# A change to a kernel

A Trainium2 kernel in raw Bass. Each change is traced through the code before it is run; then its result is given, and at the end why.

## The inputs

From the reference program:

~~~python
kernel_name = 'mk_prb_d4_jaxref_r8_c8f0d7'
~~~

The reference program's inputs, by name, type and shape:

~~~text
L0_attn_hidden_states: float32 [4, 1024, 256]
L0_attn_w_qkv: float32 [768, 256]
L0_attn_b_qkv: float32 [768]
L0_ffn_Wsh_up: float32 [2, 256, 128]
L0_ffn_Wsh_down: float32 [2, 128, 256]
L0_ffn_Wrt_up: float32 [16, 256, 128]
L0_ffn_Wrt_down: float32 [16, 128, 256]
L0_ffn_W_router: float32 [256, 16]
L1_attn_wq: float32 [256, 256]
L1_attn_wk: float32 [256, 256]
L1_attn_wv: float32 [256, 256]
L1_attn_wo: float32 [256, 256]
L1_attn_lq1: float32 [32]
L1_attn_lk1: float32 [32]
L1_attn_lq2: float32 [32]
L1_attn_lk2: float32 [32]
L1_ffn_gate_cp: float32 [2033]
L1_ffn_up_cp: float32 [2033]
L1_ffn_down_cp: float32 [2033]
L2_attn_norm1_w: float32 [256]
L2_attn_norm1_b: float32 [256]
L2_attn_norm2_w: float32 [256]
L2_attn_norm2_b: float32 [256]
L2_attn_time_decay: float32 [256]
L2_attn_time_faaaa: float32 [256]
L2_attn_Wr: float32 [256, 256]
L2_attn_Wk: float32 [256, 256]
L2_attn_Wv: float32 [256, 256]
L2_attn_Wo: float32 [256, 256]
L2_attn_time_mix_r: float32 [1, 1, 256]
L2_attn_time_mix_k: float32 [1, 1, 256]
L2_attn_time_mix_v: float32 [1, 1, 256]
L2_attn_Wcr: float32 [256, 256]
L2_attn_Wck: float32 [256, 768]
L2_attn_Wcv: float32 [768, 256]
L2_attn_cm_mix: float32 [1, 1, 256]
L2_ffn_w_gate_up: float32 [2048, 256]
L2_ffn_w_proj: float32 [256, 1024]
L3_attn_w_qkv: float32 [768, 256]
L3_attn_b_qkv: float32 [768]
L3_attn_w_out: float32 [256, 256]
L3_attn_b_out: float32 [256]
L3_ffn_gate_w: float32 [8, 256]
L3_ffn_w_up: float32 [704, 256]
L3_ffn_w_gate: float32 [704, 256]
L3_ffn_w_down: float32 [256, 704]
L3_ffn_up_A: float32 [8, 16, 256]
L3_ffn_up_B: float32 [8, 704, 16]
L3_ffn_gate_A: float32 [8, 16, 256]
L3_ffn_gate_B: float32 [8, 704, 16]
L3_ffn_down_A: float32 [8, 16, 704]
L3_ffn_down_B: float32 [8, 256, 16]
~~~

## The kernel

This version passes the check below. Parts that the changes do not touch are left out, as marked.

~~~python
import concourse.bass as bass
from concourse import mybir
from contextlib import ExitStack, contextmanager
import numpy as np
F32 = mybir.dt.float32
F16 = mybir.dt.float16
BF16 = mybir.dt.bfloat16
F32R = mybir.dt.float32r
U32 = mybir.dt.uint32
ALU = mybir.AluOpType
ACT = mybir.ActivationFunctionType
AX = mybir.AxisListType
RMAX = bass.bass_isa.ReduceOp.max
RADD = bass.bass_isa.ReduceOp.add
B, S, D = 4, 1024, 256
P = 128
H = P // 2
NT = S // P
KD = D // P
CH = 512
NC = S // CH
TC = CH // P
HD = 16
NM = 16
# ... lines 25 to 28 left out
E_SH, E_RT, F0 = 2, 16, 128
SLOT_TILES = 2 * NT + E_RT
EXPERT = 2 * KD * F0
# ... lines 32 to 36 left out
NSEG = 6
GROUP = 64
ARENA = 49584
QT = 256
# ... lines 41 to 49 stand in the diff
def stage(nc, *names, pool=False):
    with ExitStack() as ctx:
        sems = [ctx.enter_context(nc.semaphore(n)) for n in names]
        with nc.Block(no_gpsimd_drain=not pool) as block:
            yield (block, *sems)
        for s in sems:
            nc.sync.sem_clear(s)
        nc.all_engine_barrier(sem_only=True)
# ... lines 58 to 71 left out
def fetch_next(sp, m, src, batch):
# ... lines 73 to 75 left out
    sp.dma_start(m.x[:, :, :], tiles_of(src)[:, bass.ds(batch * NT + NT, NT), :]).then_inc(m.x_in, 16)
# ... lines 77 to 83 left out
class Arena:
    def __init__(self, tensor, start=0):
        self.tensor, self.at = tensor, start
    def take(self, *dims, dtype=F32):
        n = int(np.prod(dims))
        words = n if dtype in (F32, F32R, U32) else -(-n // 2)
        ap = self.tensor[:, self.at:self.at + words]
        self.at += words
        assert self.at <= self.tensor.shape[1], self.at
        return view(ap if dtype == ap.dtype else ap.bitcast(dtype), *dims)
# ... lines 94 to 161 left out
def load_weights(nc, m, early, early_in, late=(), late_in=None, fetch=None):
# ... lines 163 to 179 left out
class Normalisation:
    SEMAPHORES = ("src_in", "stats", "std_in", "std_done", "rstd_in", "normed", "tile_turned", "pair_stored")
    def __init__(self, m, src, dst, dst_t, sems, fetched=False, bias=None, scale_w=None, scale_b=None, after=None):
        self.m, self.src, self.dst, self.dst_t, self.fetched, self.bias = m, src, dst, dst_t, fetched, bias
        self.scale_w, self.scale_b = scale_w, scale_b
        self.after = after
# ... lines 186 to 192 left out
    def vector(self, dve, weights=None):
        src = self.src
        for t in range(NT):
            if self.after is not None:
                dve.wait_ge(self.after.normed, t + 1)
            if self.fetched and t % 2 == 0:
                dve.wait_ge(self.src_in, t // 2 + 1)
            dve.bn_stats(self.st[:, t, :], src[:, t, :]).then_inc(self.stats, 1)
        for t in range(NT):
            dve.wait_ge(self.stats, t + 1)
            dve.bn_aggr(self.var[:, t, :], self.st[:, t, :]).then_inc(self.std_in, 1)
        dve.wait_ge(self.std_in, NT)
        dve.tensor_scalar(self.veps, self.var[:, :, 1], LN_EPS, None, ALU.add).then_inc(self.std_in, 1)
        dve.wait_ge(self.std_done, 1)
        dve.reciprocal(self.rstd, self.std).then_inc(self.rstd_in, 1)
        dve.wait_ge(self.rstd_in, 1)
        for t in range(NT):
            dve.tensor_scalar(self.dst[:, t, :], src[:, t, :], self.var[:, t, 0:1], self.rstd[:, t:t + 1],
                              ALU.subtract, ALU.mult).then_inc(self.normed, 1)
        if self.bias is not None:
            dve.wait_ge(self.normed, NT)
            dve.wait_ge(*weights)
            dve.tensor_tensor(src[:, :, :], src[:, :, :], self.bias[:, :].unsqueeze(1).broadcast_to([P, NT, D]), ALU.add)
    def tensor(self, pe):
        for t in range(NT):
            pe.wait_ge(self.normed, t + 1)
            for k in range(KD):
                at = (2 * k + t % 2) * P
# ... lines 221 to 223 left out
    def scalar(self, act):
        m = self.m
        if self.fetched:
            act.wait_ge(m.x_in, 16)
            for t in range(0, NT, 2):
                if t % TC == 0:
                    act.wait_ge(m.stored[t // TC], 16)
                act.activation(self.src[:, t:t + 2, :], m.x[:, t:t + 2, :], ACT.Copy).then_inc(self.src_in, 1)
        act.wait_ge(self.std_in, NT + 1)
        act.activation(self.std, self.veps, ACT.Sqrt).then_inc(self.std_done, 1)
        for i in range(NT // 2):
            act.wait_ge(self.turned, 2 * (i + 1))
            cols = slice(2 * i * P, 2 * (i + 1) * P)
            pair = m.ps[:, self.bank + i, :].rearrange("p (k n) -> p k n", k=KD)
            if self.scale_w is None:
                act.activation(self.dst_t[:, :, cols], pair, ACT.Identity).then_inc(self.stored, 1)
            else:
                for k in range(KD):
                    last = act.activation(self.dst_t[:, k, cols], pair[:, k, :], ACT.Identity,
                                          bias=self.scale_b[:, k:k + 1], scale=self.scale_w[:, k:k + 1])
                last.then_inc(self.stored, 1)
# ... lines 245 to 256 left out
def normalise_twice(nc, m, f, scale_w, scale_b):
    n = len(Normalisation.SEMAPHORES)
    seconds = [f"second_{name}" for name in Normalisation.SEMAPHORES]
    with stage(nc, *Normalisation.SEMAPHORES, *seconds, pool=True) as (block, *sems):
        first = Normalisation(m, m.acc, f.xn, m.xn_t, sems[:n], fetched=True)
        second = Normalisation(m, f.xn, f.n, f.h_t[:, :, 1:S + 1], sems[n:], scale_w=scale_w, scale_b=scale_b,
# ... lines 263 to 271 left out
        @block.scalar
        def _(act):
            first.scalar(act)
            second.scalar(act)
# ... lines 276 to 282 stand in the diff
    def sums(t):
        return m.small[:, (t % 2) * gh:(t % 2 + 1) * gh]
    def roots(t):
        return m.small[:, (2 + t % 2) * gh:(3 + t % 2) * gh]
    half = HD // 2
    if isinstance(table, int):
        cos = [m.cos[:, table, t, :].unsqueeze(1).broadcast_to([P, gh, HD]) for t in range(NT)]
        sin = [m.sin[:, table, t, :].unsqueeze(1).broadcast_to([P, gh, HD]) for t in range(NT)]
    else:
# ... lines 292 to 299 stand in the diff
        @block.tensor
        def _(pe):
            def turn(t):
                pe.wait_ge(stacked, 2 * (t + 1))
                if t >= 2:
                    pe.wait_ge(stored, t - 1)
# ... lines 306 to 310 left out
                last.then_inc(turned, 1)
            norm.tensor(pe)
            pe.wait_ge(*weights)
            for t in range(NT):
                if t >= 2:
                    pe.wait_ge(taken, 2 * (t - 1))
# ... lines 317 to 322 stand in the diff
                                         wqkv[:, k, c0:c0 + w], start=(k == 0), stop=(k == KD - 1))
# ... lines 324 to 329 stand in the diff
        def _(dve):
            step = Steps(dve, steps)
            def take(t):
                qk = a.qk[:, t % 3, :]
                v_out = a.v[:, t, :, 0:vd]
                dve.wait_ge(proj, t + 1)
                if t >= 3:
                    dve.wait_ge(stacked, 2 * (t - 2))
                psv = m.ps[:, 2 * (t % 2) + 1, 0:D].rearrange("p (h c) -> p h c", h=heads)
                if bias is not None:
                    dve.tensor_tensor(qk, m.ps[:, 2 * (t % 2), :], bias[:, 0:512], ALU.add).then_inc(taken, 1)
                    dve.tensor_tensor(v_out, psv, bias[:, 512:768].rearrange("p (h c) -> p h c", h=heads),
                                      ALU.add).then_inc(taken, 1)
                else:
                    dve.tensor_copy(qk, m.ps[:, 2 * (t % 2), :]).then_inc(taken, 1)
                    dve.tensor_copy(v_out, psv).then_inc(taken, 1)
            def mean_squares(t):
                ss = sums(t)
                dve.wait_ge(squared, t + 1)
                step(dve.tensor_reduce(ss, a.t1[:, t % 2, :].rearrange("p (h c) -> p h c", c=HD), AX.X, ALU.add))
                dve.tensor_scalar(ss, ss, 1.0 / HD, RMS_EPS, ALU.mult, ALU.add).then_inc(rms_in, 1)
            def rotate(t):
# ... lines 352 to 356 left out
                dve.wait_ge(taken, 2 * t + 1)
                if rms:
                    dve.wait_ge(rms_std, t + 1)
# ... lines 360 to 366 left out
                dve.tensor_tensor(qk, t1, a.t2[:, t % 2, :], ALU.add).then_inc(rotated, 1)
            norm.vector(dve, weights)
            dve.wait_ge(*weights)
            for t in range(NT + lag):
                if t < NT:
                    take(t)
                if 0 <= t - behind < NT:
# ... lines 374 to 379 stand in the diff
                act.wait_ge(turned, t + 1)
                b0 = 4 + 2 * (t % 2)
                act.activation(a.qk_t[:, :, :, t * P:(t + 1) * P].rearrange("p n j c -> p j n c"),
                               m.ps[:, b0:b0 + 2, :].bitcast(F16).rearrange("p j (n c) -> p j n c", c=P),
                               ACT.Copy).then_inc(stored, 1)
            def square(t):
                act.wait_ge(taken, 2 * t + 1)
                if t >= 2:
                    act.wait_ge(rotated, t - 1)
                act.activation(a.t1[:, t % 2, :], a.qk[:, t % 3, :], ACT.Square).then_inc(squared, 1)
            def root(t):
                act.wait_ge(rms_in, t + 1)
                act.activation(roots(t), sums(t), ACT.Sqrt).then_inc(rms_std, 1)
            def high(t):
                qk3 = a.qk[:, t % 3, :].rearrange("p (h c) -> p h c", c=HD)
                act.wait_ge(rotated, t + 1)
                if t == 0:
                    act.wait_ge(cleared, 3)
                act.activation(slots(a.qs, t % 2)[:, :, 0:2, :],
                               qk3[:, 0:NM, :].unsqueeze(2).broadcast_to([P, NM, 2, HD]), ACT.Copy).then_inc(hi, 1)
                act.activation(slots(a.ks, t % 2)[:, :, 0:3:2, :],
                               qk3[:, NM:2 * NM, :].unsqueeze(2).broadcast_to([P, NM, 2, HD]),
                               ACT.Copy).then_inc(hi, 1)
            norm.scalar(act)
            for t in range(NT + lag):
                if rms and t < NT:
                    square(t)
                if t >= lag:
                    store(t - lag)
                if 0 <= t - behind < NT:
# ... lines 410 to 415 stand in the diff
            pool.memset(a.ks[:, :, :].bitcast(F32), 0.0).then_inc(cleared, 1)
            pool.wait_ge(cleared, 2)
            pool.memset(a.ks[:, :, :].rearrange("p b (h c) -> p b h c", c=64)[:, :, :, M_ROW:M_ROW + 2],
                        1.0).then_inc(cleared, 1)
            pool.memset(a.v[:, :, :, vd:vd + 1], 1.0)
            for t in range(NT):
                qk3 = a.qk[:, t % 3, :].rearrange("p (h c) -> p h c", c=HD)
                qs4, ks4 = slots(a.qs, t % 2), slots(a.ks, t % 2)
                pool.wait_ge(hi, 2 * (t + 1))
                pool.tensor_tensor(qs4[:, :, 2, :], qk3[:, 0:NM, :], qs4[:, :, 0, :], ALU.subtract).then_inc(stacked, 1)
                pool.tensor_tensor(ks4[:, :, 1, :], qk3[:, NM:2 * NM, :], ks4[:, :, 0, :],
                                   ALU.subtract).then_inc(stacked, 1)
class MaximumPass:
    SEMAPHORES = ("score_pair_in", "score_pair_out", "max_steps", "max_split", "max_rows_set_0", "max_rows_set_1")
    def __init__(self, m, a, sems):
        self.m, self.a, self.maps = m, a, 4
        self.pair_in, self.pair_out, self.steps, self.split_done, *self.rows_set = sems
        self.step_count = 0
        self.items, self.done = [], {}
# ... lines 435 to 446 left out
    def share_out(self, slots, group):
        total = 0.0
        for key, number, banks in slots:
            total += number
            start = len(self.banks)
            while len(self.banks) < min(group * round(total / group), len(self.items)):
                self.banks.append(banks[len(self.banks) % len(banks)])
            self.share[key] = range(start, len(self.banks))
        assert len(self.banks) == len(self.items)
    def pair_banks(self, n):
        return self.m.ps[:, self.banks[n]:self.banks[n] + 2, :]
    def tensor_item(self, pe, n):
# ... lines 459 to 463 left out
        before = [i for i in range(n) if self.banks[i] == self.banks[n]]
# ... lines 465 to 474 left out
        diag = qt // TC == c
# ... lines 476 to 487 left out
    def step(self, dve, instruction):
        self.step_count += 1
        instruction.then_inc(self.steps, 1)
        dve.wait_ge(self.steps, self.step_count)
    def tensor_share(self, pe, key):
        for n in self.share.get(key, ()):
            self.tensor_item(pe, n)
    def vector_share(self, dve, key):
        for n in self.share.get(key, ()):
            self.vector_item(dve, n)
# ... lines 498 to 518 left out
    def sync_share(self, sp, key):
        for n in self.share.get(key, ()):
            if self.items[n][0] == "turn":
                g = self.items[n][1]
                sp.wait_ge(self.pair_out, n + 1)
                for h in range(self.maps):
                    r0 = M_ROW + 64 * (h % 2)
                    sp.dma_start(self.a.q[r0:r0 + 2, (g * self.maps + h) // 2, :],
                                 self.a.mrow[2 * h:2 * h + 2, g % 2, :]).then_inc(self.rows_set[g % 2], 16)
# ... lines 528 to 534 left out
def attention(nc, m, a, maps, width, wout, out_scale, batch, fetch=None, store=None, routed=None):
    groups, pairs = NM // maps, maps // 2
    ring = a.p.shape[1]
    lag = 2
    units = [(c, g, kt) for c in range(NC) for g in range(groups) for kt in range(TC * (c + 1))]
# ... lines 540 to 560 left out
    with stage(nc, "scored", "exped", "masked", "summed", "evac", "turned", "steps", "given", "y_turned", "y_stored",
# ... lines 562 to 675 left out
        def _(dve):
# ... lines 677 to 687 left out
            def give(t, half):
# ... lines 689 to 694 left out
                heads = CH // width
# ... lines 696 to 706 left out
                else:
                    vd = 2 * HD
# ... lines 709 to 712 left out
                    spread = lambda i: r2[:, :, i].unsqueeze(2).broadcast_to([P, heads // 2, vd])
# ... lines 714 to 734 left out
            for block in range(n_blocks + lag):
# ... lines 736 to 739 left out
                for v in range(2 * block, 2 * block + 2) if block < n_blocks else ():
                    n = v // pairs
                    q0 = first_query(n)
                    if on_diagonal(n):
                        dve.wait_ge(exped, v + 1)
                        diag = a.p[:, v % ring, :, q0:q0 + P]
# ... lines 746 to 754 left out
def attention_memory(m, ar, heads, vd, groups, ring):
# ... lines 756 to 765 left out
        a.mp = ar.take(4, NT, 2)
# ... lines 767 to 769 left out
    base = ar.at
    a.free = base
    a.p = ar.take(ring, 2, CH)
    pre = Arena(ar.tensor, base)
    a.qk = pre.take(3, 512)
    a.t1 = pre.take(2, 512)
    a.t2 = pre.take(2, 512)
    a.qs = pre.take(2, NM * 64, dtype=F16)
    a.ks = pre.take(2, NM * 64, dtype=F16)
    pre = Arena(ar.tensor, key_place)
    a.xn = pre.take(NT, D)
    return a
GATED_WORDS = 5 * CH
FFN_PARTS = 2 * KD * S + 4 * F1 // P * CH
def gated_memory(data, parts):
    f = Memory()
    ar = Arena(data)
    f.inter = ar.take(3, CH)
    f.gate = ar.take(2, CH)
    ar = Arena(parts)
# ... lines 790 to 792 left out
def gated_ffn(nc, m, f, wg, wu, wd, rms, batch, store):
    ni = F1 // P
    units = NC * ni
    with stage(nc, "x_high", "x_low", "upped", "silued", "gated", "high", "low", "square_even", "square_odd", "summed",
# ... lines 797 to 856 left out
        def _(act):
# ... lines 858 to 861 left out
            def split(n):
# ... lines 863 to 884 left out
        def _(dve):
# ... lines 886 to 892 left out
            def split(n):
# ... lines 894 to 941 left out
        if rms:
            @block.gpsimd
            def _(pool):
                for n in range(units):
# ... lines 946 to 954 left out
                    else:
                        pool.wait_ge(square_odd, n // 2 + 1)
                    if i >= 1:
                        if i >= 2:
# ... lines 959 to 975 stand in the diff
        m, f = self.m, self.f
        self.bank = bank
        pe.wait_ge(self.chosen, 1)
        flat = f.chosen[:, :, :].rearrange("p t e -> p (t e)")
        pe.matmul(m.ps[:, bank, 0:NT * E_RT], f.before[:, :], flat, start=True, stop=False, skip_group_check=True)
        for t in range(NT - 1):
            later = NT - 1 - t
            pe.matmul(m.ps[:, bank, (t + 1) * E_RT:NT * E_RT].rearrange("p (t e) -> p t e", e=E_RT), f.ones[:, :],
                      f.chosen[:, t, :].unsqueeze(1).broadcast_to([P, later, E_RT]), start=False,
                      stop=(t == NT - 2), skip_group_check=True)
        for t in range(NT):
            last = pe.matmul(m.ps[:, bank, NT * E_RT:(NT + 1) * E_RT], f.ones[:, :], f.chosen[:, t, :],
                             start=(t == 0), stop=(t == NT - 1), skip_group_check=True)
        last.then_inc(self.ranked, 1)
    def scalar(self, act):
        act.wait_ge(self.shifted, 1)
        act.activation(self.f.prob[:, :, :], self.f.prob[:, :, :], ACT.Exp).then_inc(self.exped, 1)
    def vector(self, dve, part, bank=None):
        m, f = self.m, self.f
        mx = m.small[:, 0:NT]
# ... lines 996 to 1002 stand in the diff
        step = self.step
        if part == 1:
            dve.wait_ge(self.exped, 1)
            step(dve.tensor_reduce(mx, f.prob[:, :, :], AX.X, ALU.add))
            step(dve.reciprocal(mx, mx))
            step(dve.tensor_tensor(f.prob[:, :, :], f.prob[:, :, :], spread(), ALU.mult))
# ... lines 1009 to 1018 left out
        if part == 3:
            numbers = m.iota16[:, :].unsqueeze(1).broadcast_to([P, NT, E_RT])
            for r in range(2):
                dve.tensor_tensor(f.one_hot[:, r, :, :], numbers,
                                  f.idxf[:, :, r:r + 1].broadcast_to([P, NT, E_RT]), ALU.is_equal).then_inc(self.steps, 1)
            step.count += 2
            dve.wait_ge(self.steps, step.count)
            dve.tensor_tensor(f.chosen[:, :, :], f.one_hot[:, 0, :, :], f.one_hot[:, 1, :, :],
                              ALU.add).then_inc(self.chosen, 1)
        if part == 4:
# ... lines 1029 to 1031 left out
            dve.wait_ge(self.ranked, 1)
# ... lines 1033 to 1037 left out
            step(dve.scalar_tensor_tensor(f.place[:, :, :], first.unsqueeze(1).broadcast_to([P, NT, E_RT]), float(P),
                                          ranks, ALU.mult, ALU.add))
            for r in range(2):
                dve.tensor_tensor(f.one_hot[:, r, :, :], f.one_hot[:, r, :, :], f.place[:, :, :],
                                  ALU.mult).then_inc(self.steps, 1)
# ... lines 1043 to 1071 stand in the diff
            return dram[g * 4 * P:(g + 1) * 4 * P, :].rearrange("(i p) d -> p i d", p=P)
        @block.tensor
        def _(pe):
# ... lines 1075 to 1082 stand in the diff
                last.then_inc(upped, 1)
            def down(c):
                pe.wait_ge(gelued, E_SH * (c + 1))
                for j in range(TC):
# ... lines 1087 to 1093 left out
            def tile_turn(i):
                g = i // 2
                pe.wait_ge(slots_in[g % 4], 16 * (g // 4 + 1))
                if i >= 1:
                    pe.wait_ge(turn_kept, i)
                for half in range(2):
                    for k in range(KD):
# ... lines 1101 to 1117 stand in the diff
                    pe.wait_ge(kept, i - 1)
                for half in range(2):
# ... lines 1120 to 1156 stand in the diff
            for i in range(pairs + 2):
                if i < pairs:
                    act.wait_ge(turned, i + 1)
                    if i >= 2:
                        act.wait_ge(tile_upped, i - 1)
                    act.activation(f.slots_t[:, i % 2, :, :], m.ps[:, 0, :].rearrange("p (k n) -> p k n", k=KD),
                                   ACT.Copy).then_inc(turn_kept, 1)
                if 1 <= i <= pairs:
                    act.wait_ge(tile_upped, i)
                    if i >= 3:
                        act.wait_ge(tile_downed, i - 2)
                    act.activation(f.tile_mid[:, (i - 1) % 2, :], m.ps[:, 1, 0:2 * P],
                                   ACT.Gelu).then_inc(tile_gelued, 1)
# ... lines 1170 to 1178 left out
        def _(dve):
            def add(c):
                for j in range(TC):
                    t = c * TC + j
# ... lines 1183 to 1208 stand in the diff
                                            a.xn[:, t, :], None).then_inc(m.scattered, 16)
            pool.wait_ge(m.scattered, 16 * 2 * NT)
        @block.sync
        def _(sp):
            def fetch_slots(g):
                sp.dma_start(f.slots[:, g % 4, :, :], slots_of(m.slots_x, g)).then_inc(slots_in[g % 4], 16)
            def fetch_weights(i):
                for half in range(2):
                    e = sp.value_load(f.tile_weights[0:1, 2 * i + half:2 * i + half + 1], min_val=E_SH,
                                      max_val=E_SH + E_RT - 1)
                    sp.dma_start(f.w_tile[:, i % 4, half, :],
                                 w_dram[bass.ds(e, 1), :, :].rearrange("a p n -> p (a n)")).then_inc(weights_in[i % 4], 16)
# ... lines 1221 to 1235 stand in the diff
                    fetch_slots(i // 2 + 4)
# ... lines 1237 to 1243 stand in the diff
                    sp.dma_start(slots_of(m.slots_y, g), f.made[:, g % 2, :, :]).then_inc(m.made_stored[g % 2], 16)
# ... lines 1245 to 1254 stand in the diff
        units = []
        for n, (kind, t) in enumerate(tiles):
            if kind == "gu":
                for w, win in ((wg, f.win[:, 0, t, :]), (wu, f.win[:, 1, t, :])):
                    units.append((n, win, [part[:, :, t * P:(t + 1) * P] for part in w]))
            else:
                h, c = divmod(t, 4)
                units.append((n, f.win[:, 2, t, :], [part[:, 2 * c:2 * c + 2, h * P:(h + 1) * P] for part in wd]))
        @block.sync
        def _(sp):
            for i, win in enumerate((io.win_gate, io.win_up)):
                sp.dma_start(f.win[:, i, :, :], rows(win)).then_inc(windows_in, 16)
            for h in range(KD):
# ... lines 1268 to 1308 stand in the diff
                act.activation(f.whole[:, i % 2, :, :], turned_w, ACT.Copy).then_inc(stored, 1)
        @block.gpsimd
        def _(pool):
            for i, (n, win, out) in enumerate(units):
                pool.wait_ge(stored, 2 * (i + 1))
                pool.tensor_tensor(out[1], f.whole[:, i % 2, :, :], out[0].bitcast(F32), ALU.subtract).then_inc(split, 1)
def lambda_scalar(nc, m, f, io):
    n = 2 * HD
    with stage(nc, "lam_in", "steps", "dots", "exped") as (block, lam_in, steps, dots, exped):
        @block.sync
        def _(sp):
            for i, src in enumerate((io.lq1, io.lk1, io.lq2, io.lk2)):
                sp.dma_start(f.lqk[:, i, :], src.partition_broadcast(P)).then_inc(lam_in, 16)
        @block.vector
        def _(dve):
# ... lines 1324 to 1328 left out
            dve.wait_ge(exped, 1)
# ... lines 1330 to 1403 left out
def mixed_with_last(dve, step, out, h_t, mix, omix, j):
    for k in range(KD):
        step(dve.tensor_scalar(out[:, k, :], h_t[:, k, 0:S], omix[:, j, k:k + 1], None, ALU.mult))
        ins = dve.scalar_tensor_tensor(out[:, k, :], h_t[:, k, 1:S + 1], mix[:, j, k:k + 1], out[:, k, :],
# ... lines 1408 to 1411 left out
def time_mix(nc, m, f, w, batch, fetch):
    order = (("k", w.wk, 1), ("v", w.wv, 2), ("r", w.wr, 0))
    with stage(nc, "mixed", "steps", "proj", "k_kept", "kv_made", "r_kept", "wkv", "outed", "added", "summed") as \
# ... lines 1415 to 1451 left out
        def _(dve):
# ... lines 1453 to 1455 left out
            for u in range(4):
                dve.wait_ge(proj, 4 + u + 1)
                dve.wait_ge(k_kept, u + 1)
                part = f.kk[:, u // 2, (u % 2) * CH:(u % 2 + 1) * CH]
# ... lines 1460 to 1597 left out
def lora_experts(nc, m, f, w, a, batch, fetch, weights):
    with stage(nc, "low_in", "low_read", "low_made", "firsts", "seconds", "silued", "gated", "weighted", "mixed",
# ... lines 1600 to 1602 left out
        units = NQ * M3
        tiles = QT // P
# ... lines 1605 to 1609 left out
        mp = MaximumPass(m, a, max_sems)
# ... lines 1611 to 1613 left out
        def part(n, j):
# ... lines 1615 to 1772 left out
def program(nc, io, out):
    with ExitStack() as ctx:
        def sb(name, shape, dt=F32):
            return ctx.enter_context(nc.sbuf_tensor(name, shape, dt))
        m = Memory()
        m.ps = ctx.enter_context(nc.psum_tensor("ps", [P, 8, CH], F32))
# ... lines 1779 to 1781 left out
        m.stored = [ctx.enter_context(nc.semaphore(f"sums_stored_{c}")) for c in range(NC)]
        m.ident = sb("ident", [P, P])
# ... lines 1784 to 1803 left out
        late_in = ctx.enter_context(nc.semaphore("late_in"))
        early_in = ctx.enter_context(nc.semaphore("early_in"))
        raw_in = [ctx.enter_context(nc.semaphore(f"raw_in_{i}")) for i in range(3)]
        early_done, late_done = 0, 0
# ... lines 1808 to 1816 left out
        with place("arena0", ARENA) as arena:
            ar = start(arena)
            wqkv = ar.take(KD, 3 * D)
            bqkv = ar.take(3 * D)
            f = Memory()
            w_all = ar.take(E_SH * EXPERT)
            f.w_tile = ar.take(4, 2, EXPERT)
            wroute = ar.take(KD, E_RT)
# ... lines 1825 to 1834 left out
            setup_constants(nc, m, f, io)
            early = [(wqkv, rows(io.w_qkv0)), (bqkv, io.b_qkv0.partition_broadcast(P)), (wroute, rows(io.w_router0))]
            late = [(w_all.rearrange("p (e n) -> p e n", n=EXPERT), io.w_experts0[0:E_SH].rearrange("e p n -> p e n"))]
            load_weights(nc, m, early, early_in, late, late_in)
            early_done += 16 * len(early)
            late_done += 16 * len(late)
            a = attention_memory(m, ar, NM, HD, NM // 4, 8)
            a.xn = xn
            ar = Arena(arena, a.free)
            f.prob = ar.take(NT, E_RT)
            f.idx = ar.take(NT, 8, dtype=U32)
            f.idxf = ar.take(NT, 8)
            f.one_hot = ar.take(2, NT, E_RT)
            f.chosen = ar.take(NT, E_RT, dtype=BF16)
            f.few = ar.take(3, E_RT)
            f.over = ar.take(E_RT, NT)
            f.place = ar.take(NT, E_RT)
            f.pos = ar.take(2, NT)
            f.ended = ar.take(SLOT_TILES, E_RT)
            f.tile_of = ar.take(SLOT_TILES)
            f.tile_weights = ar.take(SLOT_TILES, dtype=U32)
            at = ar.at
            f.mid = ar.take(E_SH * NC, CH)
            ar = Arena(arena, at)
            f.slots = ar.take(4, 4, D)
# ... lines 1860 to 1867 stand in the diff
        with place("arena1", fixed) as arena, place("weight_parts1", split, F32R) as parts:
            ar = start(arena)
            wqkv = ar.take(KD, 3 * D)
            wo = ar.take(KD, D)
            turn = (ar.take(2 * NM * HD), ar.take(2 * NM * HD))
            ar = Arena(parts)
# ... lines 1874 to 1876 left out
            early = [*[(wqkv[:, :, j * D:(j + 1) * D], rows(w)) for j, w in enumerate((io.wq1, io.wk1, io.wv1))],
                     (wo, rows(io.wo1)), (turn[0], io.cos1.partition_broadcast(P)),
                     (turn[1], io.sin1.partition_broadcast(P))]
            load_weights(nc, m, early, early_in, fetch=m.sums)
            early_done += 16 * len(early)
            with place("making1", rest) as making:
# ... lines 1883 to 1889 stand in the diff
                f.dot = ar.take(2, 2 * HD)
                spline_weights(nc, m, f, io, wg, wu, wd)
                lambda_scalar(nc, m, f, io)
            with nc.Fori(0, B) as b:
                with place("attention1", rest) as data:
                    a = attention_memory(m, Arena(data), NM // 2, 2 * HD, NM // 2, 6)
# ... lines 1896 to 1899 left out
        fixed, split = 12000, 3 * KD * F1
        rest = ARENA - fixed - split
        with place("arena2", fixed) as arena, place("weights2", split, F32R) as parts:
# ... lines 1903 to 1919 left out
            with place("making2", rest) as making:
                part = 8 * D
# ... lines 1922 to 1961 left out
        with place("arena3", ARENA) as arena:
            ar = start(arena)
            wqkv = ar.take(KD, 3 * D)
            bqkv = ar.take(3 * D)
# ... lines 1966 to 1998 left out
            at = ar.at
# ... lines 2000 to 2025 left out
def spline_grid(n_ctrl):
# ... lines 2027 to 2033 left out
    basis = np.zeros((NSEG, F1, D))
# ... lines 2035 to 2091 left out
def kernel(**inputs):
# ... lines 2093 to 2096 left out
    io = Memory()
    io.__dict__.update({n: nc.dram_tensor(n, a.shape, mybir.dt.from_np(a.dtype), kind="ExternalInput").ap()
# ... lines 2099 to 2103 left out
~~~

## The check

Each version is built for the chip and then run in the instruction-level simulator with its race detector on. The run must end, and the outputs must be finite and agree with the reference within bounds. A version can fail by a data race, a semaphore race, a deadlock, NaN or inf, wrong values, a read of memory that it has not written, or a refusal by the build. The simulator fills memory that was never written with NaN and refuses most reads of bytes that still belong to an earlier tile.

## Change 1, to the kernel above

~~~diff
--- before.py
+++ after.py
@@ -41,9 +41,8 @@
 NQ = S // QT
 MIXED = M3 + 4
 M_ROW = 48
-LEAD = 2
 COMBINED = 15
-WAITING = 20
+AHEAD = 6
 class Memory:
     pass
 @contextmanager
@@ -276,7 +275,7 @@
         @block.gpsimd
         def _(pool):
             pool.memset(f.h_t[:, :, 0:1], 0.0)
-def attention_operands(nc, m, a, out_bias, wqkv, bias, table, rms, heads, vd, weights):
+def attention_operands(nc, m, a, out_bias, wqkv, bias, table, rms, heads, vd, weights, routed=None, w_router=None):
     gh = 2 * NM
     behind = 1 if rms else 0
     lag = 2 + behind
@@ -292,8 +291,12 @@
         cos, sin = ([v.rearrange("p (h c) -> p h c", c=HD)] * NT for v in table)
     names = ["proj", "taken", "steps", "pool_done", "rotated", "hi", "stacked", "turned", "stored", "cleared",
              "rms_in", "rms_std", "squared"]
-    with stage(nc, *names, *Normalisation.SEMAPHORES, pool=True) as (block, proj, taken, steps, pool_done, rotated, hi, stacked, turned, stored,
-                               cleared, rms_in, rms_std, squared, *norm_sems):
+    n_norm = len(Normalisation.SEMAPHORES)
+    with stage(nc, *names, *Normalisation.SEMAPHORES, *(Routing.SEMAPHORES if routed is not None else ()), pool=True) as \
+            (block, proj, taken, steps, pool_done, rotated, hi, stacked, turned, stored,
+             cleared, rms_in, rms_std, squared, *norm_sems):
+        routing = Routing(m, routed, w_router, norm_sems[n_norm:]) if routed is not None else None
+        norm_sems = norm_sems[:n_norm]
         norm = Normalisation(m, m.acc, a.xn, m.xn_t, norm_sems, fetched=True, bias=out_bias)
         def slots(stack, buf):
             return stack[:, buf, :].rearrange("p (h s c) -> p h s c", h=NM, c=HD)
@@ -317,6 +320,10 @@
                 pe.wait_ge(norm.stored, t // 2 + 1)
                 if t == 2:
                     pe.wait_ge(norm.stored, NT // 2)
+                    if routing is not None:
+                        routing.tensor_logits(pe)
+                if t == 4 and routing is not None:
+                    pe.wait_ge(routing.shifted, 1)
                 for j, (c0, w) in enumerate(((0, 512), (512, 256))):
                     for k in range(KD):
                         last = pe.matmul(m.ps[:, 2 * (t % 2) + j, 0:w], m.xn_t[:, k, t * P:(t + 1) * P],
@@ -324,6 +331,9 @@
                 last.then_inc(proj, 1)
                 if t >= lag:
                     turn(t - lag)
+            if routing is not None:
+                pe.wait_ge(taken, 2 * (NT - 1))
+                routing.tensor_ranks(pe, 0)
             for t in range(NT - lag, NT):
                 turn(t)
         @block.vector
@@ -374,6 +384,10 @@
                     rotate(t - behind)
                 if rms and t < NT:
                     mean_squares(t)
+                if routing is not None and 2 <= t < 6:
+                    routing.vector(dve, t - 2)
+            if routing is not None:
+                routing.vector(dve, 4, 0)
         @block.scalar
         def _(act):
             def store(t):
@@ -410,6 +424,8 @@
                     high(t - behind)
                 if rms and t < NT:
                     root(t)
+                if t == 2 and routing is not None:
+                    routing.scalar(act)
         @block.gpsimd
         def _(pool):
             pool.memset(a.qs[:, :, :].bitcast(F32), 0.0).then_inc(cleared, 1)
@@ -959,17 +975,16 @@
                             pool.wait_ge(summed, adds(n - 1))
                         pool.tensor_tensor(f.acc[:, c, :], f.acc[:, c, :], f.sq[:, n % 2, :], ALU.add).then_inc(summed, 1)
 class Routing:
-    SEMAPHORES = ("logits", "route_steps", "shifted", "exped", "chosen", "ranked", "tiles_known", "placed")
+    SEMAPHORES = ("logits", "route_steps", "shifted", "exped", "chosen", "ranked")
     PARTS = 5
     def __init__(self, m, f, w_router, sems):
         self.m, self.f, self.w_router = m, f, w_router
-        (self.logits, self.steps, self.shifted, self.exped, self.chosen, self.ranked, self.tiles_known,
-         self.placed) = sems
+        self.logits, self.steps, self.shifted, self.exped, self.chosen, self.ranked = sems
     def tensor_logits(self, pe):
         m = self.m
         for t in range(NT):
             for k in range(KD):
-                last = pe.matmul(m.ps[:, 1, t * E_RT:(t + 1) * E_RT], m.xn_t[:, k, t * P:(t + 1) * P],
+                last = pe.matmul(m.ps[:, 1, D + t * E_RT:D + (t + 1) * E_RT], m.xn_t[:, k, t * P:(t + 1) * P],
                                  self.w_router[:, k, :], start=(k == 0), stop=(k == KD - 1))
         last.then_inc(self.logits, 1)
     def tensor_ranks(self, pe, bank):
@@ -996,7 +1011,7 @@
         spread = lambda: mx.unsqueeze(2).broadcast_to([P, NT, E_RT])
         if part == 0:
             self.step = Steps(dve, self.steps)
-            lg = m.ps[:, 1, 0:NT * E_RT].rearrange("p (t e) -> p t e", e=E_RT)
+            lg = m.ps[:, 1, D:D + NT * E_RT].rearrange("p (t e) -> p t e", e=E_RT)
             dve.wait_ge(self.logits, 1)
             self.step(dve.reduce_max(mx, lg, AX.X))
             dve.tensor_tensor(f.prob[:, :, :], lg, spread(), ALU.subtract).then_inc(self.shifted, 1)
@@ -1043,29 +1058,28 @@
             step.count += 2
             dve.wait_ge(self.steps, step.count)
             step(dve.tensor_reduce(f.pos[:, :, :], f.one_hot[:, :, :, :], AX.X, ALU.add))
-            dve.tensor_copy(f.slot[:, :, :], f.pos[:, :, :]).then_inc(self.placed, 1)
+            dve.tensor_copy(f.slot[:, :, :], f.pos[:, :, :])
             step(dve.tensor_tensor(f.ended[:, :, :], f.tile_number[:, :, :],
                                    upto.unsqueeze(1).broadcast_to([P, SLOT_TILES, E_RT]), ALU.is_ge))
             step(dve.tensor_reduce(f.tile_of[:, :], f.ended[:, :, :], AX.X, ALU.add))
             step(dve.tensor_scalar(f.tile_of[:, :], f.tile_of[:, :], float(E_RT - 1), float(E_SH), ALU.min, ALU.add))
-            dve.tensor_copy(f.tile_weights[:, :], f.tile_of[:, :]).then_inc(self.tiles_known, 1)
-def experts(nc, m, f, a, w_router, w_all, w_dram, weights, batch, fetch):
+            dve.tensor_copy(f.tile_weights[:, :], f.tile_of[:, :])
+def experts(nc, m, f, a, w_all, w_dram, weights, batch, fetch):
     pairs = SLOT_TILES // 2
     groups = pairs // 2
-    n_max = len(MaximumPass.SEMAPHORES)
     with stage(nc, "upped", "gelued", "downed", "added", "slots_in_0", "slots_in_1", "slots_in_2",
                "slots_in_3", "weights_in_0", "weights_in_1", "weights_in_2", "weights_in_3", "turned", "turn_kept", "tile_upped", "tile_gelued", "tile_downed", "kept",
-               *MaximumPass.SEMAPHORES, *Routing.SEMAPHORES, pool=True) as \
+               *MaximumPass.SEMAPHORES, pool=True) as \
             (block, upped, gelued, downed, added, slots_in_0, slots_in_1, slots_in_2, slots_in_3,
              weights_in_0, weights_in_1, weights_in_2, weights_in_3, turned,
              turn_kept, tile_upped, tile_gelued, tile_downed, kept, *sems):
         weights_in = (weights_in_0, weights_in_1, weights_in_2, weights_in_3)
         slots_in = (slots_in_0, slots_in_1, slots_in_2, slots_in_3)
-        mp = MaximumPass(m, a, sems[:n_max])
-        routing = Routing(m, f, w_router, sems[n_max:])
-        ahead = [(("route", i), LEAD, (4, 6)) for i in range(Routing.PARTS)] + [(("scatter",), WAITING, (4, 6))]
-        rest = len(mp.items) - LEAD * Routing.PARTS - WAITING
-        mp.share_out(ahead + [(("tiles", i), rest / (pairs + 2), (4, 6)) for i in range(pairs + 2)], 2)
+        mp = MaximumPass(m, a, sems)
+        ahead = 4 * AHEAD
+        rest = len(mp.items) - ahead
+        mp.share_out([(("shared", i), AHEAD, (4, 6)) for i in range(4)] +
+                     [(("tiles", i, p), rest / (2 * pairs + 2), (4, 6)) for i in range(pairs + 1) for p in range(2)], 2)
         def product(j):
             return m.ps[:, 2 + j // 2, (j % 2) * D:(j % 2 + 1) * D]
         def slots_of(dram, g):
@@ -1075,8 +1089,6 @@
             def up(c, e):
                 if c >= 1:
                     pe.wait_ge(gelued, E_SH * (c - 1) + e + 1)
-                elif e == 1:
-                    pe.wait_ge(routing.shifted, 1)
                 for k in range(KD):
                     last = pe.matmul(m.ps[:, e, :], w_all[:, e * EXPERT + k * F0:e * EXPERT + (k + 1) * F0],
                                      m.xn_t[:, k, c * CH:(c + 1) * CH], start=(k == 0), stop=(k == KD - 1))
@@ -1101,17 +1113,17 @@
                         last = pe.transpose(m.ps[:, 0, (2 * k + half) * P:(2 * k + half + 1) * P],
                                             f.slots[:, g % 4, 2 * (i % 2) + half, k * P:(k + 1) * P], m.ident[:, :])
                 last.then_inc(turned, 1)
-            def tile_up_products(i):
-                pe.wait_ge(weights_in[i % 4], 32 * (i // 4 + 1))
-                pe.wait_ge(turn_kept, i + 1)
-                if i >= 1:
-                    pe.wait_ge(tile_gelued, i)
-                for half in range(2):
-                    for k in range(KD):
-                        last = pe.matmul(m.ps[:, 1, half * P:(half + 1) * P], f.w_tile[:, i % 4, half, k * F0:(k + 1) * F0],
-                                         f.slots_t[:, i % 2, k, half * P:(half + 1) * P], start=(k == 0),
-                                         stop=(k == KD - 1))
-                last.then_inc(tile_upped, 1)
+            def tile_up(i, half):
+                if half == 0:
+                    pe.wait_ge(weights_in[i % 4], 32 * (i // 4 + 1))
+                    pe.wait_ge(turn_kept, i + 1)
+                    if i >= 1:
+                        pe.wait_ge(tile_gelued, i)
+                for k in range(KD):
+                    last = pe.matmul(m.ps[:, 1, half * P:(half + 1) * P], f.w_tile[:, i % 4, half, k * F0:(k + 1) * F0],
+                                     f.slots_t[:, i % 2, k, half * P:(half + 1) * P], start=(k == 0), stop=(k == KD - 1))
+                if half == 1:
+                    last.then_inc(tile_upped, 1)
             def tile_down(i):
                 pe.wait_ge(tile_gelued, i + 1)
                 if i >= 2:
@@ -1120,37 +1132,35 @@
                     last = pe.matmul(m.ps[:, 2 + i % 2, half * D:(half + 1) * D], f.tile_mid[:, i % 2, half * P:(half + 1) * P],
                                      f.w_tile[:, i % 4, half, KD * F0:EXPERT], start=True, stop=True)
                 last.then_inc(tile_downed, 1)
-            routing.tensor_logits(pe)
             pe.wait_ge(*weights)
             up(0, 0)
-            mp.tensor_share(pe, ("route", 0))
             up(0, 1)
-            mp.tensor_share(pe, ("route", 1))
+            mp.tensor_share(pe, ("shared", 0))
             up(1, 0)
             up(1, 1)
+            mp.tensor_share(pe, ("shared", 1))
             down(0)
-            mp.tensor_share(pe, ("route", 2))
+            mp.tensor_share(pe, ("shared", 2))
             down(1)
-            mp.tensor_share(pe, ("route", 3))
-            routing.tensor_ranks(pe, 0)
-            mp.tensor_share(pe, ("route", 4))
-            mp.tensor_share(pe, ("scatter",))
+            mp.tensor_share(pe, ("shared", 3))
             pe.wait_ge(added, NT)
             for i in range(pairs + 2):
                 if i < pairs:
                     tile_turn(i)
                 if 1 <= i <= pairs:
-                    tile_up_products(i - 1)
-                mp.tensor_share(pe, ("tiles", i))
+                    tile_up(i - 1, 0)
+                mp.tensor_share(pe, ("tiles", i, 0))
+                if 1 <= i <= pairs:
+                    tile_up(i - 1, 1)
                 if i >= 2:
                     tile_down(i - 2)
+                mp.tensor_share(pe, ("tiles", i, 1))
         @block.scalar
         def _(act):
             def gelu(c, e):
                 act.wait_ge(upped, E_SH * c + e + 1)
                 act.activation(f.mid[:, E_SH * c + e, :], m.ps[:, e, :], ACT.Gelu).then_inc(gelued, 1)
             gelu(0, 0)
-            routing.scalar(act)
             gelu(0, 1)
             gelu(1, 0)
             gelu(1, 1)
@@ -1183,26 +1193,19 @@
                     dve.wait_ge(downed, 2 * (t // 2) + 2)
                     dve.tensor_tensor(m.acc[:, t, :], product(j), m.acc[:, t, :], ALU.add).then_inc(added, 1)
             mp.vector_start(dve)
-            routing.vector(dve, 0)
-            mp.vector_share(dve, ("route", 0))
-            routing.vector(dve, 1)
-            mp.vector_share(dve, ("route", 1))
-            routing.vector(dve, 2)
+            mp.vector_share(dve, ("shared", 0))
+            mp.vector_share(dve, ("shared", 1))
             add(0)
-            mp.vector_share(dve, ("route", 2))
-            routing.vector(dve, 3)
+            mp.vector_share(dve, ("shared", 2))
             add(1)
-            mp.vector_share(dve, ("route", 3))
-            routing.vector(dve, 4, 0)
-            mp.vector_share(dve, ("route", 4))
-            mp.vector_share(dve, ("scatter",))
+            mp.vector_share(dve, ("shared", 3))
             for i in range(pairs + 2):
-                mp.vector_share(dve, ("tiles", i))
+                for part in range(2):
+                    mp.vector_share(dve, ("tiles", i, part))
         @block.gpsimd
         def _(pool):
             forget(pool, m.combined_in)
             pool.wait_ge(m.slots_zeroed, 16)
-            pool.wait_ge(routing.placed, 1)
             for r in range(2):
                 for t in range(NT):
                     pool.indirect_dma_start(m.slots_x[:, :], bass.IndirectOffsetOnAxis(f.slot[:, r, t:t + 1], 0),
@@ -1221,15 +1224,13 @@
             fetch_next(sp, m, fetch, batch)
             for made_stored in m.made_stored:
                 sp.sem_clear(made_stored)
-            for part in range(Routing.PARTS):
-                mp.sync_share(sp, ("route", part))
-            sp.wait_ge(routing.tiles_known, 1)
             for i in range(4):
                 fetch_weights(i)
-            mp.sync_share(sp, ("scatter",))
             sp.wait_ge(m.scattered, 16 * 2 * NT)
             for g in range(4):
                 fetch_slots(g)
+            for i in range(4):
+                mp.sync_share(sp, ("shared", i))
             for i in range(pairs + 2):
                 if i % 2 == 1 and i // 2 + 4 < groups:
                     sp.wait_ge(turned, i + 1)
@@ -1237,7 +1238,8 @@
                 if i >= 2 and i + 2 < pairs:
                     sp.wait_ge(tile_downed, i - 1)
                     fetch_weights(i + 2)
-                mp.sync_share(sp, ("tiles", i))
+                for part in range(2):
+                    mp.sync_share(sp, ("tiles", i, part))
                 if i >= 3 and i % 2 == 1:
                     g = (i - 2) // 2
                     sp.wait_ge(kept, 2 * (g + 1))
@@ -1245,10 +1247,12 @@
             mp.sync_end(sp)
 def spline_weights(nc, m, f, io, wg, wu, wd):
     nt = F1 // P
-    with stage(nc, "windows_in", "basis_in_0", "basis_in_1", "formed", "steps", "turned", "stored", "split",
-               pool=True) as \
-            (block, windows_in, basis_in_0, basis_in_1, formed, steps, turned, stored, split):
-        basis_in = (basis_in_0, basis_in_1)
+    ring = f.basis.shape[1]
+    with stage(nc, "windows_in", "basis_in_0", "basis_in_1", "basis_in_2", "basis_in_3", "formed", "spread", "steps",
+               "turned", "stored", "split", pool=True) as \
+            (block, windows_in, basis_in_0, basis_in_1, basis_in_2, basis_in_3, formed, spread, steps, turned, stored,
+             split):
+        basis_in = (basis_in_0, basis_in_1, basis_in_2, basis_in_3)
         basis_gu = io.basis.rearrange("s (t p) n -> t p s n", p=P)
         basis_d = io.basis.rearrange("s (h p c) n -> h c p s n", p=P, c=4)
         tiles = [("gu", t) for t in range(nt)] + [("d", t) for t in range(nt)]
@@ -1268,41 +1272,55 @@
                 sp.dma_start(f.win[:, 2, 4 * h:4 * h + 4, :],
                              io.win_down.rearrange("(h p c) s -> h p c s", p=P, c=4)[h]).then_inc(windows_in, 16)
             for n, (kind, t) in enumerate(tiles):
-                if n >= 2:
-                    last_use = max(i for i, u in enumerate(units) if u[0] == n - 2)
-                    sp.wait_ge(formed, last_use + 1)
+                if n >= ring:
+                    sp.wait_ge(turned, max(i for i, u in enumerate(units) if u[0] == n - ring) + 1)
                 src = basis_gu[t] if kind == "gu" else basis_d[t // 4][t % 4]
-                sp.dma_start(f.basis[:, n % 2, :, :], src).then_inc(basis_in[n % 2], 16)
+                sp.dma_start(f.basis[:, n % ring, :, :], src).then_inc(basis_in[n % ring], 16)
         @block.vector
         def _(dve):
             step = Steps(dve, steps)
             dve.wait_ge(windows_in, 64)
             for i, (n, win, out) in enumerate(units):
-                dve.wait_ge(basis_in[n % 2], 16 * (n // 2 + 1))
-                if i >= 2:
-                    dve.wait_ge(turned, i - 1)
-                w = f.w[:, i % 2, :]
-                step(dve.tensor_scalar(w, f.basis[:, n % 2, 0, :], win[:, 0:1], None, ALU.mult))
+                if i >= 4:
+                    dve.wait_ge(turned, i - 3)
+                if i % 2 == 1:
+                    for s in range(NSEG):
+                        ins = dve.tensor_scalar(f.diag[:, i // 2 % 2, s, :], m.ident[:, :], win[:, s:s + 1], None,
+                                                ALU.mult)
+                    ins.then_inc(spread, 1)
+                    continue
+                dve.wait_ge(basis_in[n % ring], 16 * (n // ring + 1))
+                w = f.w[:, i // 2 % 2, :]
+                step(dve.tensor_scalar(w, f.basis[:, n % ring, 0, :], win[:, 0:1], None, ALU.mult))
                 for s in range(1, NSEG):
-                    ins = dve.scalar_tensor_tensor(w, f.basis[:, n % 2, s, :], win[:, s:s + 1], w, ALU.mult, ALU.add)
+                    ins = dve.scalar_tensor_tensor(w, f.basis[:, n % ring, s, :], win[:, s:s + 1], w, ALU.mult, ALU.add)
                     if s < NSEG - 1:
                         step(ins)
                 ins.then_inc(formed, 1)
         @block.tensor
         def _(pe):
-            for i in range(len(units)):
-                pe.wait_ge(formed, i + 1)
-                if i >= 2:
-                    pe.wait_ge(stored, 2 * (i - 1))
-                for k in range(KD):
-                    last = pe.transpose(m.ps[:, i % 2, k * P:(k + 1) * P], f.w[:, i % 2, k * P:(k + 1) * P],
-                                        m.ident[:, :])
+            for i, (n, win, out) in enumerate(units):
+                if i >= 4:
+                    pe.wait_ge(stored, 2 * (i - 3))
+                if i % 2 == 0:
+                    pe.wait_ge(formed, i // 2 + 1)
+                    for k in range(KD):
+                        last = pe.transpose(m.ps[:, i % 4, k * P:(k + 1) * P], f.w[:, i // 2 % 2, k * P:(k + 1) * P],
+                                            m.ident[:, :])
+                else:
+                    pe.wait_ge(basis_in[n % ring], 16 * (n // ring + 1))
+                    pe.wait_ge(spread, i // 2 + 1)
+                    for k in range(KD):
+                        for s in range(NSEG):
+                            last = pe.matmul(m.ps[:, i % 4, k * P:(k + 1) * P],
+                                             f.basis[:, n % ring, s, k * P:(k + 1) * P], f.diag[:, i // 2 % 2, s, :],
+                                             start=(s == 0), stop=(s == NSEG - 1))
                 last.then_inc(turned, 1)
         @block.scalar
         def _(act):
             for i, (n, win, out) in enumerate(units):
                 act.wait_ge(turned, i + 1)
-                turned_w = m.ps[:, i % 2, 0:D].rearrange("p (k n) -> p k n", k=KD)
+                turned_w = m.ps[:, i % 4, 0:D].rearrange("p (k n) -> p k n", k=KD)
                 if i >= 2:
                     act.wait_ge(split, i - 1)
                 act.activation(out[0], turned_w, ACT.Copy).then_inc(stored, 1)
@@ -1860,8 +1878,8 @@
             f.slots_t = ar.take(2, KD, 2 * P)
             f.tile_mid = ar.take(2, 2 * P)
             with nc.Fori(0, B) as b:
-                attention_operands(nc, m, a, None, wqkv, bqkv, 0, False, NM, HD, (early_in, early_done))
-                experts(nc, m, f, a, wroute, w_all, io.w_experts0, (late_in, late_done), b, io.x)
+                attention_operands(nc, m, a, None, wqkv, bqkv, 0, False, NM, HD, (early_in, early_done), f, wroute)
+                experts(nc, m, f, a, w_all, io.w_experts0, (late_in, late_done), b, io.x)
                 attention(nc, m, a, 4, 32, None, 1.0, b, store=m.sums, routed=f)
         fixed, split = 2 * NT * D + 3 * KD * D + KD * D + 4 * NM * HD, 6 * KD * F1
         rest = ARENA - fixed - split
@@ -1883,7 +1901,8 @@
                 f = Memory()
                 ar = Arena(making)
                 f.win = ar.take(3, F1 // P, NSEG)
-                f.basis = ar.take(2, NSEG, D)
+                f.basis = ar.take(4, NSEG, D)
+                f.diag = ar.take(2, NSEG, P)
                 f.w = ar.take(2, D)
                 f.whole = ar.take(2, KD, P)
                 f.lqk = ar.take(4, 2 * HD)
~~~

### Trace

1. The diff, in order.
- Constants: `LEAD` and `WAITING` go, `AHEAD = 6` arrives.
- `attention_operands` gains `routed`, `w_router`, six routing semaphores and a `Routing` object.
- PE there gains `tensor_logits` at t == 2 (bank 1, columns 256 to 383), a wait on `shifted` at t == 4, and `tensor_ranks` in bank 0 after the loop.
- DVE there gains parts 0 to 3 after trips 2 to 5 and part 4 after the loop. ACT gains the `Exp` after trip 2.
- `Routing` loses `tiles_known` and `placed`.
- `experts` loses all routing. Its maximum shares are keyed `("shared", i)` and `("tiles", i, p)`, and `tile_up` is split by half.
- `spline_weights` gets a four-deep basis ring, a `diag` buffer, four PSUM banks and matmuls on odd units.
- The arena0 call of `attention_operands` passes `f, wroute`, and `making1` gains `f.diag` and a larger `f.basis`.

2. PSUM for the logits. PE at t = 2 has waited `taken` >= 2, so both halves of tile 0 have left banks 0 and 1, and it waits `norm.stored` >= 4, so all of `m.xn_t` exists. The logits use 256 + 128 = 384 columns' end in bank 1; the tile-2 v product uses 0:256. Its `start=True` clears written-bits for the bank, but every logits group is already closed, and the Trainium skill's PSUM page says only bits, not data, are cleared. DVE part 0 reads bank 1 after `take(2)`, whose `proj` >= 3 follows those matmuls. Tile 4 is the next user of bank 1, and PE waits `pe.wait_ge(routing.shifted, 1)` first. Closed by that line.

3. Ranks. After the loop PE waits `taken` >= 14, so tile 6 has left bank 0; tile 7 is in banks 2 and 3. The ranks fill columns 0 to 143 of bank 0. Turns use banks 4 to 7 by `b0 = 4 + 2 * (t % 2)`. No overlap.

4. Could the new waits form a cycle? Logits need only the normalisation. DVE part 0 (trip 2) needs logits, issued before PE's tile-2 products. ACT's `Exp` needs `shifted`. Part 1 (trip 3) needs `exped`; ACT reaches it after `high(2)`, which needs `rotated` >= 3, given on DVE trip 2. ACT `store(0)` needs `turned` >= 1, from `turn(0)` in PE trip 2. Ranks need `chosen` from trip 5, and part 4 needs `ranked`. No printed wait points backwards.

5. Who owns the SBUF bytes that routing writes during this earlier stage? In the arena0 code:
`a = attention_memory(m, ar, NM, HD, NM // 4, 8)`, then `ar = Arena(arena, a.free)`, then `f.prob = ar.take(NT, E_RT)`.
In `attention_memory`: `base = ar.at`, `a.free = base`, `pre = Arena(ar.tensor, base)`, `a.qk = pre.take(3, 512)`.
So `f.prob` and `a.qk` both start at word `base`. `a.qk` is 1536 words: slot 0 is 0:512, slot 1 is 512:1024, slot 2 is 1024:1536.

6. Offsets of the routing buffers from `base`: prob 0:128, idx 128:192, idxf 192:256, one_hot 256:512, chosen (BF16, 128 elements in 64 words) 512:576, few 576:624, over 624:752, place 752:880, pos 880:896, ended 896:1408, tile_of 1408:1440, tile_weights 1440:1472. All of it lies inside `a.qk`. Formerly routing ran in `experts`, after the stage that uses `a.qk` had closed. Now both live in one stage. The diff does not move either allocation.

7. Is there an order that keeps them apart? DVE by hand, with `rms` False, `behind` 0 and `lag` 2:
- Trip 2: `take(2)` and `rotate(2)` in slot 2, then part 0 writes `f.prob` (slot 0, words 0:128) and increments `shifted`.
- Trip 3: `take(3)` writes `qk = a.qk[:, 0, :]`, with a bias tensor or a copy, after waiting `proj` >= 4 and `stacked` >= 2. Only then does the trip reach part 1, which waits `exped`.
ACT: after `high(2)`, `act.wait_ge(self.shifted, 1)` and then `act.activation(self.f.prob[:, :, :], self.f.prob[:, :, :], ACT.Exp)`.

8. Does `proj` >= 4 or `stacked` >= 2 imply that the `Exp` finished? `proj` 4 needs PE trip 3, which waits `taken` >= 4 and `norm.stored`; its `turn(0)` of the previous trip needs `stacked` 2. `stacked` 2 needs Pool tile 0, which needs `hi` >= 2, from ACT `high(0)`, two trips before the `Exp`. Neither wait goes through `exped`. PE's wait on `shifted` is at t == 4 and does not cover the `Exp` in any case. So DVE's write of `a.qk` slot 0 and ACT's read and write of `f.prob` touch words 0:128 with no ordering. The Trainium skill's overview states that engines run in parallel and synchronise only through semaphores. This is a race on every schedule, as the accesses are unordered by any printed wait.

9. An earlier pair: part 0 writes `f.prob` on trip 2, while Pool tile 0 reads `qk3` of slot 0 with `pool.wait_ge(hi, 2)`. DVE first waits `stacked` >= 2 in `take(3)`, later than part 0. `logits` comes from PE before `turn(0)`, so it does not bring `stacked` either. Lines 352 to 356 of `rotate` are left out and might carry such a wait; step 8 involves `take(3)` after all of them and no instance of `rotate` on trips 0 to 2 can wait for an `Exp` that follows trip 2's `shifted`. The finding of step 8 stands without those lines.

10. Values would suffer too: `take(3)` overwrites prob in slot 0 before part 1 reads it, and `take(4)` fills slot 1 before `chosen` and later parts use it. In the other direction, part 1 (trip 3) rewrites words 0:128 of slot 0 after `rotate(3)`, corrupting q of tile 3 before `high(3)`.

11. `experts`. `f.slot` and `f.tile_weights` are now written one stage earlier, so the removed `placed` and `tiles_known` waits are replaced by the stage's end and `nc.all_engine_barrier`. The share keys stop at `pairs`, but `share.get(key, ())` covers i = 17. Four shares of 6 plus 34 of `rest / 34` add back to the item count. `tile_up` half 1 keeps its increment on the last matmul.

12. `spline_weights`. Unit i uses bank i % 4 and waits `stored` >= 2(i - 3), covering unit i - 4. `f.w` and `f.diag` slot i // 2 % 2 were last used by unit i - 4, covered by `turned` >= i - 3. A basis slot is refilled after `turned` of its tile's last unit; `turned` of an even unit implies `formed`. The odd matmul gives basis.T times diag, the transposed scaled tile, for one segment at a time with start at s = 0. Growth is 3072 + 1536 words, small against `rest`. Closed.

13. Weighing: the aliasing of `f.prob` with `a.qk` slot 0 is the sole fault found, and it appears in the first batch's first operand stage. The race detector should object to unordered accesses before any output is compared, though wrong values would follow otherwise. The forecast is a data race in SBUF between DVE and ACT (or Pool).

Verdict before the run: it fails with a data race (chance of passing: 3 in 100).

### Result

The version failed with a data race.

~~~text
RaceCondition: Single-core race (core 0)
WRITE(arena0) without proper synchronization with prior op READ(arena0) which is Activation instruction #11, but this WRITE is only synchronized with Activation instructions through #10.
Prior Instruction I-679 : ACT Activation wait:S[cleared]>=3 out=[dt.float16@arena0_set+80160:[[99168, 128], [64, 16], [1, 32]]] in=[dt.float32@arena0_set+36496:[[49584, 128], [16, 16], [0, 2], [1, 16]], 0, 1, 0] func=ActivationFunctionType.Copy  update:S[hi]++1
Current Instruction I-547 : DVE TensorTensor wait:S[route_steps]>=1 out=[dt.float32@arena0_set+36496:[[49584, 128], [1, 128]]] in=[dt.float32@ps_set+768:[[4096, 128], [1, 128]], dt.float32@small_set:[[128, 128], [1, 8], [0, 16]]] op=AluOpType.subtract  update:S[shifted]++1
  Fi
~~~

## Trying a fix

Steps 5, 6 and 9 found this aliasing: DVE I-547 writes `f.prob` at word 36496 while Activation I-679, `high(0)`, may still read `a.qk` slot 0 there. Routing needs its own words. The same slip recurs between `f.mid` and `f.slots`, since `placed` no longer delays the scatter.

~~~diff
--- before.py
+++ after.py
@@ -1859,5 +1859,5 @@
             a = attention_memory(m, ar, NM, HD, NM // 4, 8)
             a.xn = xn
-            ar = Arena(arena, a.free)
+            ar = Arena(arena, a.free + 4 * 4 * D + E_SH * NC * CH)
             f.prob = ar.take(NT, E_RT)
             f.idx = ar.take(NT, 8, dtype=U32)
@@ -1872,7 +1872,6 @@
             f.tile_of = ar.take(SLOT_TILES)
             f.tile_weights = ar.take(SLOT_TILES, dtype=U32)
-            at = ar.at
-            f.mid = ar.take(E_SH * NC, CH)
-            ar = Arena(arena, at)
+            f.mid = Arena(arena, a.free + 4 * 4 * D).take(E_SH * NC, CH)
+            ar = Arena(arena, a.free)
             f.slots = ar.take(4, 4, D)
             f.slots_t = ar.take(2, KD, 2 * P)
~~~

From `a.free`, operands end at 5632; routing takes 6144:7616, inside the 8192 words of `a.p`. `f.slots` takes 0:4096 and `f.mid` 4096:6144. `f.mid` shares words only with `f.slots_t` and `f.tile_mid`, first written after PE's wait for `added`. Left-out routing or attention lines may hide another unordered access, for example around `f.slot`, but no printed line shows one. A pass is likely. Chance of passing: 80 in 100.

The patched version passed the check.

The pass confirms that the layout removes the reported race. Moving `f.mid` cures a second one by the printed waits, though no run tested that hunk alone. No order is added and no overlap given up. The forecast's "shares words only with `f.slots_t` and `f.tile_mid`" is false: words 4096:6144 also hold parts of `a.qs`, `a.ks` and `a.p`, used in other stages. The patched version was not run on a chip.

## Why change 1 failed

The rule for the reported fault is that a write needs an ordering after an earlier read or write of the same bytes by another engine. The Trainium skill's overview says that engines synchronise only through semaphores. Before the change, the end of the stage with its `nc.all_engine_barrier` stood between the reads of `a.qk` and the routing.

The second fault falls under the same rule, with a DMA as writer. `f.mid` and `f.slots` both began at `at`. Before the change Pool waited for `placed`, which DVE gave in part 4, after `add(1)` had waited for `downed`; so `m.scattered`, and with it `fetch_slots`, came after every read of `f.mid`. After the change Pool's only printed wait before the scatter is for `m.slots_zeroed`. By the printed lines SP waits only for `m.scattered` before it fills `f.slots`, while ACT may still write `f.mid` and `down` read it. PE's wait for `added` does not hold SP.

A chip would be harmed by the first fault (not run): by program order `take(3)` overwrites `f.prob` before part 1 reads it.

The trace in hindsight. Steps 5 to 7 decided it by finding the shared base and one stage for both users. Step 8's pair, `Exp` against `take(3)`, is a real overlap but not the reported one. Step 9 came nearer: it had part 0's write against tile 0's slot, with Pool as reader where the message has ACT. It left open whether the unprinted lines of `rotate` held a wait; the result settles that none ordered this pair.

Step 4's "Logits need only the normalisation" is false: PE also waits for `taken` >= 2 before them, as step 2 has it. That wait is for tile 0 and closes no cycle.

Step 10 is too firm: "corrupting q of tile 3 before `high(3)`" is only possible. `high(3)` waits `rotated` >= 4, given in `rotate(3)`, and nothing orders it after part 1's later write. Its `take(4)` clause shows no lost value: `take(4)` runs on trip 4 and part 3 first writes `f.chosen` on trip 5. A loss by program order that the step missed is `take(6)`, which refills slot 0 over the `f.one_hot` that part 3 wrote on trip 5 and part 4 reads after the loop.

Step 11 is right that the stage's end replaces `placed` and `tiles_known` for `f.slot` and `f.tile_weights`. It did not ask what else `placed` ordered: it also kept `fetch_slots` behind the last read of `f.mid`. Step 13 therefore weighed one fault where the printed code holds two.

To carry over. When work moves from a later stage into an earlier one, compare the arena start of each buffer it writes with the scratch that the earlier stage uses, since buffers that shared bytes across a stage barrier now need separate places where both hold live values at once, and otherwise at least an ordering. For each wait that the move removes, list everything it ordered, including buffers that it does not name.
